# A change to a kernel

A Trainium2 kernel in raw Bass. Each change is traced through the code before it is run; then its result is given, and at the end why.

## The inputs

The reference program's inputs, by name, type and shape:

~~~text
x: float32 [4, 256, 512]
ctx_4096: float32 [4, 1601, 512]
mask_BxSxS2_ff0: float32 [4, 256, 1601]
L0_xattn_wq: float32 [512, 4096]
L0_xattn_wk: float32 [512, 1024]
L0_xattn_wv: float32 [512, 1024]
L0_xattn_wo: float32 [4096, 512]
L0_ffn_gate: float32 [8, 16]
L0_ffn_kernel: float32 [512, 512]
L0_ffn_bias: float32 [512]
L0_ffn_lora_A: float32 [16, 32, 512]
L0_ffn_lora_B: float32 [16, 512, 32]
L0_ffn_lora_A_shared: float32 [32, 512]
L0_ffn_lora_B_shared: float32 [512, 32]
~~~

## The kernel

This version passes the check below. Parts that the changes do not touch are left out, as marked.

~~~python
from contextlib import ExitStack
import concourse.bass as bass
import concourse.mybir as mybir
from concourse.alu_op_type import AluOpType as ALU
F32 = mybir.dt.float32
F32R = mybir.dt.float32r
ACT = mybir.ActivationFunctionType
AX = mybir.AxisListType
P = 128
BATCH, SQ, DM = 4, 256, 512
SK = 1601
HEADS, KVH, DH = 32, 8, 128
HPG = HEADS // KVH
DC = DM // P
QT = SQ // P
NT = BATCH * QT
HW = HPG * P
SKP = SK + 1
KTILES = -(-SK // P)
KREM = SK - (KTILES - 1) * P
KCH = [(0, 402, 402), (402, 400, 400), (802, 400, 400), (1202, 400, 399)]
NCH = len(KCH)
SCH = HPG * NCH
PARTS = [(0, 0), (0, 1), (1, 0)]
RING = 3
TV, TH = -(-KTILES // 4), KTILES + 1
TG = TV + 2 * TH
LORAS, RANK = 16, 32
EPS = 1e-5
# ... lines 30 to 34 left out
    PAIRS = KVH // 2
    with ExitStack() as ctx:
        sb = lambda name, shape, dt=F32: ctx.enter_context(nc.sbuf_tensor(name, shape, dt))
        ps = lambda name: ctx.enter_context(nc.psum_tensor(name, [P, 512], F32))
        ident = sb("q_ident", [P, P])
        xt = sb("q_x", [P, NT, DM])
        xn = sb("q_norm", [P, NT, DM])
        stats = sb("q_stats", [P, NT, 6])
        mean_var = sb("q_mean_var", [P, NT, 2])
        var_eps = sb("q_var_eps", [P, NT])
        minus_half = sb("q_minus_half", [P, NT])
        rstd = sb("q_rstd", [P, NT])
        cos_t = sb("q_cos", [P, 512])
        sin_t = sb("q_sin", [P, 512])
        xT_hl = sb("q_xT_hl", [P, 2, DC, NT * P], F32R)
        w_raw = sb("q_w_raw", [P, 2, DC, HW])
        w_hl = sb("q_w_hl", [P, 2, 2, DC, HW], F32R)
# ... lines 52 to 56 left out
        x_in, tab_in = sem("q_x_in"), sem("q_tab_in")
        w_in = [sem(f"q_w_in{i}") for i in range(2)]
        ident_set, ident_done, half_set = sem("q_ident_set"), sem("q_ident_done"), sem("q_half_set")
        stat_done, aggr_done, veps_done = sem("q_stat_done"), sem("q_aggr_done"), sem("q_veps_done")
        rstd_done, xn_done = sem("q_rstd_done"), sem("q_xn_done")
        t_filled, t_hi, t_lo = sem("q_t_filled"), sem("q_t_hi"), sem("q_t_lo")
        w_hi, w_lo = sem("q_w_hi"), sem("q_w_lo")
# ... lines 64 to 68 left out
        block = ctx.enter_context(nc.Block())
        @block.sync
        def _(sp):
            sp.dma_start(xt[:, :, :], x.rearrange("b (t p) d -> p (b t) d", p=P)).then_inc(x_in, 16)
            sp.dma_start(cos_t[:, :], cos_q).then_inc(tab_in, 16)
            sp.dma_start(sin_t[:, :], sin_q).then_inc(tab_in, 16)
            for s in range(2):
                sp.dma_start(w_raw[:, s, :, :], wq_v[:, :, s * HW:(s + 1) * HW]).then_inc(w_in[s], 16)
            def store(group, s):
                sp.wait_ge(q_lo, (group + 1) * CH + LO_CREDIT)
                sp.dma_start(q_scratch[bass.ds(group, 1), :, :, :].rearrange("o n p w -> p (o n) w").bitcast(F32),
                             q_out[:, s, :, :, :].rearrange("p n h w -> p n (h w)").bitcast(F32)).then_inc(q_stored[s], 16)
            with sp.Fori(0, PAIRS - 1) as pair:
                for s in range(2):
                    group = pair * 2 + s
                    sp.wait_ge(w_lo, group + 1)
                    sp.dma_start(w_raw[:, s, :, :], wq_v[:, :, bass.ds((group + 2) * HW, HW)]).then_inc(w_in[s], 16)
                    store(group, s)
            for s in range(2):
                store(KVH - 2 + s, s)
            for s in range(2):
                sp.wait_ge(q_stored[s], 16 * (PAIRS + 1))
# ... lines 91 to 123 left out
        def _(act):
            for s in range(2):
                act.sem_inc(q_stored[s], 16)
            def weights_hi(group, s, turn):
                act.wait_ge(w_in[s], 16 * (turn + 1))
                act.wait_ge(q_filled, (group - 1) * CH + FILLED_CREDIT)
                act.activation(w_hl[:, s, 0, :, :], w_raw[:, s, :, :], ACT.Copy).then_inc(w_hi, 1)
            def queries_hi(pair, s, last=False):
                group = pair * 2 + s
                act.wait_ge(q_stored[s], 16 * (pair + 1))
                for c in range(CH):
                    hh, tc = divmod(c, 2)
                    if c == CH // 2 and not last:
                        weights_hi(group + 1, 1 - s, pair + s)
                    act.wait_ge(q_sum, group * CH + c + 1)
                    act.activation(q_out[:, s, tc * 4:tc * 4 + 4, 0, hh * P:(hh + 1) * P],
                                   rot[:, c % 2, :].rearrange("p (n q) -> p n q", q=P), ACT.Copy).then_inc(q_hi, 1)
            weights_hi(0, 0, 0)
            for n in range(NT):
                act.wait_ge(t_filled, n + 1)
                act.activation(xT_hl[:, 0, :, n * P:(n + 1) * P],
                               t_bank[n % 2][:, :].rearrange("p (c q) -> p c q", q=P), ACT.Copy).then_inc(t_hi, 1)
            with act.Fori(0, PAIRS - 1) as pair:
                for s in range(2):
                    queries_hi(pair, s)
            queries_hi(PAIRS - 1, 0)
            queries_hi(PAIRS - 1, 1, last=True)
# ... lines 151 to 185 left out
        def _(pe):
            pe.sem_inc(q_filled, FILLED_CREDIT)
            pe.wait_ge(ident_done, 1)
            for n in range(NT):
                pe.wait_ge(xn_done, n + 1)
                if n >= 2:
                    pe.wait_ge(t_lo, n - 1)
                for c in range(DC):
                    last = pe.transpose(t_bank[n % 2][:, c * P:(c + 1) * P], xn[:, n, c * P:(c + 1) * P], ident[:, :])
                last.then_inc(t_filled, 1)
            pe.wait_ge(t_lo, NT)
            with pe.Fori(0, PAIRS) as pair:
                for s in range(2):
                    group = pair * 2 + s
                    pe.wait_ge(w_lo, group + 1)
                    for c in range(CH):
                        hh, tc = divmod(c, 2)
                        bank = q_bank[c % 4]
                        pe.wait_ge(q_mul, group * CH + c - 3 + MUL_CREDIT)
                        steps = [(a, b, k) for a, b in PARTS for k in range(DC)]
                        for a, b, k in steps:
                            last = pe.matmul(bank[:, :], w_hl[:, s, a, k, hh * P:(hh + 1) * P],
                                             xT_hl[:, b, k, tc * 512:(tc + 1) * 512],
                                             start=(a, b, k) == steps[0], stop=(a, b, k) == steps[-1])
                        last.then_inc(q_filled, 1)
def attention_stage(nc, sem, ctx_t, mask, wk, wv, cos_k, sin_k, q_scratch, o_scratch):
    with ExitStack() as ctx:
        sb = lambda name, shape, dt=F32: ctx.enter_context(nc.sbuf_tensor(name, shape, dt))
        ps = lambda name: ctx.enter_context(nc.psum_tensor(name, [P, 512], F32))
        ident = sb("a_ident", [P, P])
# ... lines 216 to 220 left out
        w_raw = sb("a_w_raw", [P, DC, DH])
# ... lines 222 to 244 left out
        ident_set, ident_done = sem("a_ident_set"), sem("a_ident_done")
# ... lines 246 to 250 left out
        w_in = sem("a_w_in")
        wk_hi, wk_lo, wv_hi, wv_lo = sem("a_wk_hi"), sem("a_wk_lo"), sem("a_wv_hi"), sem("a_wv_lo")
        p_filled, vT_done = sem("a_p_filled"), sem("a_vT_done")
        k_mul, k_sum, k_hi, k_lo = sem("a_k_mul"), sem("a_k_sum"), sem("a_k_hi"), sem("a_k_lo")
# ... lines 255 to 263 left out
        VOFF = [TV, 0]
# ... lines 265 to 269 left out
        EXP_PARTS = [(0, 802), (802, SK)]
# ... lines 271 to 291 left out
        block = ctx.enter_context(nc.Block())
        @block.sync
        def _(sp):
# ... lines 295 to 299 left out
            def load_w(w, g):
                sp.dma_start(w_raw[:, :, :], w.rearrange("(c p) n -> p c n", p=P)[:, :, bass.ds(g * DH, DH)]).then_inc(w_in, 16)
# ... lines 302 to 326 left out
            def head(b, g, hg, kind):
                T = t_base(hg)
# ... lines 329 to 361 left out
        def _(pool):
# ... lines 363 to 387 left out
            def head(b, g, hg, kind):
                T = t_base(hg)
# ... lines 390 to 401 left out
        def _(act):
# ... lines 403 to 411 left out
            def high(n, T, t, i):
                act.wait_ge(t_filled, T + i + 1)
                bank, j = t_bank[i % RING], i - VOFF[t]
                if j < -1:
                    act.activation(v_hl[:, 0, 4 * i:4 * i + 4, :], bank[:, :].rearrange("p (j d) -> p j d", d=DH),
                                   ACT.Copy).then_inc(t_hi, 1)
                elif j == -1:
                    act.activation(v_hl[0:KREM, 0, KTILES - 1, :], bank[0:KREM, 0:DH], ACT.Copy).then_inc(t_hi, 1)
                elif j < KTILES:
                    if j >= RING:
                        act.wait_ge(pv_done, n * KTILES + j - RING + 1)
                    rows = key_rows(j)
                    act.activation(pT_hl[0:rows, j % RING, 0, :], bank[0:rows, :], ACT.Copy).then_inc(t_hi, 1)
                else:
                    act.activation(inv_rows[:, :], bank[:, :], ACT.Copy).then_inc(t_hi, 1)
            def half(n, T, t, more, next_b, done=0):
# ... lines 428 to 460 left out
            def head(b, g, hg, kind):
                T = t_base(hg)
# ... lines 463 to 470 left out
        def _(dve):
            def read_scores(n, t, k):
                u, c = divmod(k, NCH)
                start, _, width = KCH[c]
# ... lines 475 to 482 left out
            def context(b, q):
                c, start, real = piece(q)
                dve.wait_ge(ctx_hi, b * PIECES + q + 1)
                dve.tensor_tensor(out=ctxT_hl[:, 1, c, start:start + real], in0=ctx_raw[:, q % 2, 0:real],
                                  in1=ctxT_hl[:, 0, c, start:start + real].bitcast(F32), op=ALU.subtract).then_inc(ctx_lo, 1)
            def low(T, t, i):
                dve.wait_ge(t_hi, T + i + 1)
                bank, j = t_bank[i % RING], i - VOFF[t]
                if j < -1:
                    high, dst = v_hl[:, 0, 4 * i:4 * i + 4, :], v_hl[:, 1, 4 * i:4 * i + 4, :]
                    src = bank[:, :].rearrange("p (j d) -> p j d", d=DH)
                elif j == -1:
                    high, dst = (v_hl[0:KREM, h, KTILES - 1, :] for h in range(2))
                    src = bank[0:KREM, 0:DH]
                else:
                    high, dst = (pT_hl[0:key_rows(j), j % RING, h, :] for h in range(2))
                    src = bank[0:key_rows(j), :]
                dve.tensor_tensor(out=dst, in0=src, in1=high.bitcast(F32), op=ALU.subtract).then_inc(t_lo, 1)
            def half(n, T, t, more, hg, b, next_b, done=0):
                for i in range(done, 2):
                    low(T, t, i)
                if more:
                    dve.wait_ge(mask_in[1 - t], 16 * ((next_b if t == 1 and next_b is not None else b) + 1))
                for i in range(STEPS[t]):
# ... lines 507 to 511 left out
                    if t == 0 and next_b is not None and i < PIECES:
                        context(next_b, i)
                    if i == SUM_AT:
                        dve.wait_ge(exp_done, (n + 1) * HPG * 2)
                        dve.tensor_tensor(out=row_sum[:, :], in0=part_sum[:, t, :, 0], in1=part_sum[:, t, :, 1],
                                          op=ALU.add).then_inc(sum_done, 1)
# ... lines 518 to 524 left out
            def keys(hg, T=None):
                for c, (start, width, _) in enumerate(KCH):
                    i = hg * NCH + c
                    if c == NCH - 1 and T is not None:
                        low(T, 1, 0)
                        low(T, 1, 1)
                    bank, r = p_bank[c % 2], c % 2
                    dve.wait_ge(p_filled, hg * 2 * NCH + c + 1)
                    if T is not None or c >= 2:
                        dve.wait_ge(k_lo, i - 1)
                    cols = slice(start, start + width)
                    dve.tensor_tensor(out=rot[0:64, r, 0:width], in0=bank[64:128, 0:width], in1=sin_t[64:128, cols], op=ALU.mult)
                    dve.tensor_tensor(out=rot[64:128, r, 0:width], in0=bank[0:64, 0:width], in1=sin_t[0:64, cols], op=ALU.mult)
                    dve.tensor_tensor(out=straight[:, r, 0:width], in0=bank[:, 0:width], in1=cos_t[:, cols], op=ALU.mult).then_inc(k_mul, 1)
                    dve.wait_ge(k_mul, i + 1)
                    dve.tensor_tensor(out=rot[:, r, 0:width], in0=rot[:, r, 0:width], in1=straight[:, r, 0:width],
                                      op=ALU.add).then_inc(k_sum, 1)
            def prologue():
                dve.sem_inc(s_read, READ_CREDIT)
                dve.sem_inc(t_lo, TURN_CREDIT)
# ... lines 545 to 551 left out
            def head(b, g, hg, kind):
                T = t_base(hg)
                next_b = b + 1 if kind == "next batch" else None
                half(hg * 2, T, 0, True, hg, b, next_b)
                if kind != "end":
                    keys(hg + 1, T + TV + TH)
                half(hg * 2 + 1, T + TV + TH, 1, kind != "end", hg, b, next_b, done=2 if kind != "end" else 0)
            over_heads(dve, prologue, head)
        @block.tensor
        def _(pe):
            def project(w_hl, bank, start, width):
                steps = [(a, b, k) for a, b in PARTS for k in range(DC)]
                for a, b, k in steps:
                    last = pe.matmul(bank[:, 0:width], w_hl[:, a, k, :], ctxT_hl[:, b, k, start:start + width],
                                     start=(a, b, k) == steps[0], stop=(a, b, k) == steps[-1])
                last.then_inc(p_filled, 1)
            def keys(hg, b, T=None):
                pe.wait_ge(wk_lo, hg + 1)
                pe.wait_ge(ctx_lo, (b + 1) * PIECES)
                for c, (start, width, _) in enumerate(KCH):
                    if c == NCH - 1 and T is not None:
# ... lines 573 to 577 left out
            def values(hg):
                pe.wait_ge(wv_lo, hg + 1)
                for c, (start, width, _) in enumerate(KCH):
# ... lines 581 to 585 left out
            def scores(n, t, k):
                u, c = divmod(k, NCH)
                start, width, _ = KCH[c]
                pe.wait_ge(s_read, n * SCH + k - 1 + READ_CREDIT)
                for i, (a, b) in enumerate(PARTS):
                    last = pe.matmul(s_bank[k % 2][:, 0:width], qT_hl[:, t, a, u * P:(u + 1) * P],
                                     kT_hl[:, b, start:start + width], start=i == 0, stop=i == 2)
                last.then_inc(s_filled, 1)
            def fill(n, T, t, i, hg):
                pe.wait_ge(t_lo, T + max(0, i - RING + 1))
                bank, j = t_bank[i % RING], i - VOFF[t]
                if j < 0:
                    tiles = range(4 * i, min(4 * i + 4, KTILES))
                    pe.wait_ge(vT_done, hg * NCH + sum(start < (tiles[-1] + 1) * P for start, _, _ in KCH))
                    for v in tiles:
                        rows = key_rows(v)
                        last = pe.transpose(bank[0:rows, (v % 4) * P:(v % 4 + 1) * P], vT[:, v * P:v * P + rows], ident[:, :])
                elif j < KTILES:
                    if j == 0:
                        pe.wait_ge(exp_done, (n + 1) * HPG * 2)
                    rows = key_rows(j)
                    for u in range(HPG):
                        last = pe.transpose(bank[0:rows, u * P:(u + 1) * P], probs[:, t, u, j * P:j * P + rows], ident[:, :])
                else:
                    pe.wait_ge(wide_done, n + 1)
                    for u in range(HPG):
                        last = pe.transpose(bank[:, u * P:(u + 1) * P], inv_wide[:, u, :], ident[:, :])
                last.then_inc(t_filled, 1)
            def half(n, T, t, more, hg, done=0):
                for i in range(done, 2):
                    fill(n, T, t, i, hg)
                for i in range(STEPS[t]):
                    if i + 2 <= STEPS[t]:
                        fill(n, T, t, i + 2, hg)
                    if more:
                        for k in chunks_at[t][i]:
                            if k == 0:
                                pe.wait_ge(q_in[1 - t], 16 * (hg + 1 + t))
                            if t == 1 and k < NCH:
                                pe.wait_ge(k_lo, (hg + 1) * NCH + k + 1)
                            scores(n + 1, 1 - t, k)
                    j = i - VOFF[t]
                    if j >= 0:
                        rows = key_rows(j)
                        pe.wait_ge(t_lo, T + i + 1)
                        for p, (a, b) in enumerate(PARTS):
                            last = pe.matmul(o_bank[:, :], v_hl[0:rows, a, j, :], pT_hl[0:rows, j % RING, b, :],
                                             start=j == 0 and p == 0, stop=j == KTILES - 1 and p == 2)
                        last.then_inc(pv_done, 1)
            def prologue():
                pe.sem_inc(t_filled, TURN_CREDIT)
                pe.wait_ge(ident_done, 1)
                pe.wait_ge(pad_set, 1)
                keys(0, 0)
                pe.wait_ge(q_in[0], 16)
                pe.wait_ge(k_lo, NCH)
                for k in range(SCH):
                    scores(0, 0, k)
            def head(b, g, hg, kind):
                T = t_base(hg)
                values(hg)
                half(hg * 2, T, 0, True, hg)
                if kind != "end":
# ... lines 649 to 656 stand in the diff
        w_hl = sb("p_w_hl", [P, 2, 2, HPG, DM], F32R)
# ... lines 658 to 795 stand in the diff
        def _(pool):
            pool.memset(ident[:, :], 0.0).then_inc(ident_set, 1)
            pool.memset(minus_half[:, :], -0.5).then_inc(half_set, 1)
# ... lines 799 to 846 stand in the diff
                dve.tensor_copy(diag[rows, :], ident[rows, rows]).then_inc(diag_done, 1)
            dve.wait_ge(diag_done, APK)
            dve.wait_ge(gates_in, 16 * APK)
# ... lines 850 to 931 stand in the diff
        sem = lambda name: ctx.enter_context(nc.semaphore(name))
        q_scratch = nc.dram_tensor("q_scratch", (KVH, NT, P, 2 * HW), F32R, kind="Internal").ap()
# ... lines 934 to 942 stand in the diff
    angle = np.arange(SKP, dtype=f)[None, :] * inv_freq[:, None]
    cos, sin = np.cos(angle.astype(np.float64)), np.sin(angle.astype(np.float64))
    cos, sin = np.concatenate([cos, cos]), np.concatenate([sin, -sin])
    scale = 1.0 / np.sqrt(float(DH))
    q = lambda a: np.tile(a[:, :SQ] * scale, (1, 512 // SQ)).astype(f)
    return q(cos), q(sin), cos.astype(f), sin.astype(f)
_INS = ["x", "ctx_4096", "mask_BxSxS2_ff0", "L0_xattn_wq", "L0_xattn_wk", "L0_xattn_wv", "L0_xattn_wo",
        "L0_ffn_gate", "L0_ffn_kernel", "L0_ffn_bias", "L0_ffn_lora_A", "L0_ffn_lora_B",
        "L0_ffn_lora_A_shared", "L0_ffn_lora_B_shared"]
_TABLES = ["cos_q", "sin_q", "cos_k", "sin_k"]
def kernel(**inputs):
    import numpy as np
    import concourse.bacc as bacc
    from concourse.bass_utils import run_bass_kernel_spmd
    nc = bacc.Bacc("TRN2", target_bir_lowering=False, num_devices=1)
# ... lines 958 to 960 left out
    for name, a in named:
        arrays[f"in_{name}"] = a
        args.append(nc.dram_tensor(f"in_{name}", a.shape, mybir.dt.from_np(a.dtype), kind="ExternalInput").ap())
    args.append(nc.dram_tensor("out", (BATCH, SQ, DM), F32, kind="ExternalOutput").ap())
    program(nc, *args)
    r = run_bass_kernel_spmd(nc, [arrays], core_ids=[0])
    return r.results[0]["out"]
~~~

## The check

Each version is built for the chip and then run in the instruction-level simulator with its race detector on. The run must end, and the outputs must be finite and agree with the reference within bounds. A version can fail by a data race, a semaphore race, a deadlock, NaN or inf, wrong values, a read of memory that it has not written, or a refusal by the build. The simulator fills memory that was never written with NaN and refuses most reads of bytes that still belong to an earlier tile.

## Change 1, to the kernel above

~~~diff
--- before.py
+++ after.py
@@ -649,8 +649,12 @@
                     keys(hg + 1, b + 1 if kind == "next batch" else b, T + TV + TH)
                 half(hg * 2 + 1, T + TV + TH, 1, kind != "end", hg, done=2 if kind != "end" else 0)
             over_heads(pe, prologue, head)
-def projection_stage(nc, sem, x, wo, o_scratch, x2):
-    PAIRS = KVH // 2
+def output_stage(nc, sem, x, wo, kern, bias, gate_t, lora_a, lora_b_t, a_shared_t, b_shared_t, o_scratch, out):
+    NK = LORAS * RANK // P
+    APK = P // RANK
+    ORDER = [4, 5, 6, 7, 0, 1, 2, 3]
+    HALF = NT // 2
+    LAST = KVH - 1
     with ExitStack() as ctx:
         sb = lambda name, shape, dt=F32: ctx.enter_context(nc.sbuf_tensor(name, shape, dt))
         w_raw = sb("p_w_raw", [P, 2, HPG, DM])
@@ -658,138 +662,88 @@
         o_raw = sb("p_o_raw", [P, 2, NT, HW])
         o_hl = sb("p_o_hl", [P, 2, 2, NT, HW], F32R)
         xt = sb("p_x", [P, NT, DM])
+        ident = sb("p_ident", [P, P])
+        diag = sb("p_diag", [P, RANK])
+        bias_rows = sb("p_bias", [P, DM])
+        gates = sb("p_gates", [P, NK, NT])
+        G = sb("p_G", [P, NK, NT, RANK])
+        asT_raw = sb("p_asT_raw", [P, DC, RANK])
+        bsT_raw = sb("p_bsT_raw", [RANK, DM])
+        asT_hl = sb("p_asT_hl", [P, 2, DC, RANK], F32R)
+        bsT_hl = sb("p_bsT_hl", [RANK, 2, DM], F32R)
+        aT_hl = sb("p_aT_hl", [P, 2, DC, NT * RANK], F32R)
+        bT_hl = sb("p_bT_hl", [P, 2, 2, DM], F32R)
+        stats = sb("p_stats", [P, NT, 6])
+        mean_var = sb("p_mean_var", [P, NT, 2])
+        var_eps = sb("p_var_eps", [P, NT])
+        minus_half = sb("p_minus_half", [P, 1])
+        rstd = sb("p_rstd", [P, NT])
+        a_raw = o_raw[:, 1, 0:HALF, :]
+        bT_raw = o_raw[:, 1, HALF:NT, :]
+        xn = o_raw[:, 0, :, :]
+        y = o_raw[:, 1, :, :]
+        xT_hl = o_hl[:, 0, :, :, :]
+        k_hl = w_hl[:, 0, :, :, :]
+        ax_hl = w_hl[:, 1, :, 0:2, :]
+        axs_hl = w_hl[0:RANK, 1, :, 2:4, :]
         acc = [ctx.enter_context(nc.psum_tensor(f"p_acc{n}", [P, DM], F32)) for n in range(NT)]
-        x_in = sem("p_x_in")
+        x_in, bias_in, gates_in, lora_in = sem("p_x_in"), sem("p_bias_in"), sem("p_gates_in"), sem("p_lora_in")
         w_in = [sem(f"p_w_in{s}") for s in range(2)]
         o_in = [sem(f"p_o_in{s}") for s in range(2)]
+        ident_set, ident_done, half_set, zeroed = sem("p_ident_set"), sem("p_ident_done"), sem("p_half_set"), sem("p_zeroed")
+        diag_done, G_done = sem("p_diag_done"), sem("p_G_done")
+        shared_hi, shared_lo = sem("p_shared_hi"), sem("p_shared_lo")
+        lora_filled, lora_hi, lora_lo = sem("p_lora_filled"), sem("p_lora_hi"), sem("p_lora_lo")
         w_hi, w_lo, o_hi, o_lo = sem("p_w_hi"), sem("p_w_lo"), sem("p_o_hi"), sem("p_o_lo")
-        group_done = sem("p_group_done")
-        x2_done = sem("p_x2_done")
-        GROUP_CREDIT = 2
-        wo_v = wo.rearrange("(g h p) n -> g p h n", p=P, h=HPG)
+        tile_done = sem("p_tile_done")
+        x2_done, stat_done, aggr_done, veps_done = sem("p_x2_done"), sem("p_stat_done"), sem("p_aggr_done"), sem("p_veps_done")
+        rstd_done, xn_done, xb_done = sem("p_rstd_done"), sem("p_xn_done"), sem("p_xb_done")
+        xT_filled, xT_hi, xT_lo = sem("p_xT_filled"), sem("p_xT_hi"), sem("p_xT_lo")
+        ax_filled, ax_hi, ax_lo = sem("p_ax_filled"), sem("p_ax_hi"), sem("p_ax_lo")
+        y_filled, y_done, stored = sem("p_y_filled"), sem("p_y_done"), sem("p_stored")
+        def lora_fills():
+            for i in range(2):
+                yield acc[i][:, :].rearrange("p (c m) -> p c m", c=2), [aT_hl[:, h, 2 * i:2 * i + 2, :] for h in range(2)]
+            for i in range(2):
+                yield acc[2 + i][:, :], [bT_hl[:, h, i, :] for h in range(2)]
+        def ax_fills(half):
+            for q in range(APK):
+                rows, cols = slice(q * RANK, (q + 1) * RANK), slice(q * P, (q + 1) * P)
+                yield acc[0][rows, cols], [ax_hl[rows, h, half, cols] for h in range(2)]
+            yield acc[1][0:RANK, :], [axs_hl[:, h, half, :] for h in range(2)]
+        AX_PARTS = APK + 1
+        Y_BANK = [2, 3, 4, 5, 6, 7, 0, 1]
         block = ctx.enter_context(nc.Block())
         @block.sync
         def _(sp):
-            def load(group, s):
-                sp.dma_start(w_raw[:, s, :, :], wo_v[bass.ds(group, 1), :, :, :].rearrange("o p h n -> (o p) h n")).then_inc(w_in[s], 16)
+            def load_w(src, s):
+                sp.dma_start(w_raw[:, s, :, :], src).then_inc(w_in[s], 16)
+            def load_group(group, s):
+                load_w(wo.rearrange("(g h p) n -> g p h n", p=P, h=HPG)[bass.ds(group, 1), :, :, :].rearrange("o p h n -> (o p) h n"), s)
                 sp.dma_start(o_raw[:, s, :, :], o_scratch[bass.ds(group, 1), :, :, :].rearrange("o n p w -> p (o n) w")).then_inc(o_in[s], 16)
-            for s in range(2):
-                load(s, s)
-            sp.dma_start(xt[:, :, :], x.rearrange("b (t p) d -> p (b t) d", p=P)).then_inc(x_in, 16)
-            with sp.Fori(0, PAIRS - 1) as pair:
-                for s in range(2):
-                    group = pair * 2 + s
-                    sp.wait_ge(w_lo, group + 1)
-                    sp.wait_ge(o_lo, group + 1)
-                    load(group + 2, s)
-        @block.scalar
-        def _(act):
-            with act.Fori(0, PAIRS) as pair:
-                for s in range(2):
-                    group = pair * 2 + s
-                    act.wait_ge(group_done, group - 1 + GROUP_CREDIT)
-                    act.wait_ge(w_in[s], 16 * (pair + 1))
-                    act.activation(w_hl[:, s, 0, :, :], w_raw[:, s, :, :], ACT.Copy).then_inc(w_hi, 1)
-                    act.wait_ge(o_in[s], 16 * (pair + 1))
-                    act.activation(o_hl[:, s, 0, :, :], o_raw[:, s, :, :], ACT.Copy).then_inc(o_hi, 1)
-        @block.gpsimd
-        def _(pool):
-            with pool.Fori(0, PAIRS) as pair:
-                for s in range(2):
-                    pool.wait_ge(w_hi, pair * 2 + s + 1)
-                    pool.tensor_tensor(out=w_hl[:, s, 1, :, :], in0=w_raw[:, s, :, :],
-                                       in1=w_hl[:, s, 0, :, :].bitcast(F32), op=ALU.subtract).then_inc(w_lo, 1)
-        @block.vector
-        def _(dve):
-            with dve.Fori(0, PAIRS) as pair:
-                for s in range(2):
-                    dve.wait_ge(o_hi, pair * 2 + s + 1)
-                    dve.tensor_tensor(out=o_hl[:, s, 1, :, :], in0=o_raw[:, s, :, :],
-                                      in1=o_hl[:, s, 0, :, :].bitcast(F32), op=ALU.subtract).then_inc(o_lo, 1)
-            dve.wait_ge(x_in, 16)
-            dve.wait_ge(group_done, KVH + GROUP_CREDIT)
-            for n in range(NT):
-                dve.tensor_tensor(out=x2[:, n, :], in0=acc[n][:, :], in1=xt[:, n, :], op=ALU.add).then_inc(x2_done, 1)
-            dve.wait_ge(x2_done, NT)
-        @block.tensor
-        def _(pe):
-            pe.sem_inc(group_done, GROUP_CREDIT)
-            def group(pair, s, first=False, final=False):
-                pe.wait_ge(w_lo, pair * 2 + s + 1)
-                pe.wait_ge(o_lo, pair * 2 + s + 1)
-                for hh in range(HPG):
-                    for n in range(NT):
-                        for i, (a, b) in enumerate(PARTS):
-                            last = pe.matmul(acc[n][:, :], o_hl[:, s, a, n, hh * P:(hh + 1) * P], w_hl[:, s, b, hh, :],
-                                             start=first and hh == 0 and i == 0, stop=final and hh == HPG - 1 and i == 2)
-                last.then_inc(group_done, 1)
-            group(0, 0, first=True)
-            group(0, 1)
-            with pe.Fori(1, PAIRS - 1) as pair:
-                for s in range(2):
-                    group(pair, s)
-            group(PAIRS - 1, 0)
-            group(PAIRS - 1, 1, final=True)
-def dense_stage(nc, sem, kern, bias, gate_t, lora_a, lora_b_t, a_shared_t, b_shared_t, x2, out):
-    NK = LORAS * RANK // P
-    APK = P // RANK
-    with ExitStack() as ctx:
-        sb = lambda name, shape, dt=F32: ctx.enter_context(nc.sbuf_tensor(name, shape, dt))
-        ident = sb("d_ident", [P, P])
-        diag = sb("d_diag", [P, RANK])
-        k_raw = sb("d_k_raw", [P, DC, DM])
-        k_hl = sb("d_k_hl", [P, 2, DC, DM], F32R)
-        bias_rows = sb("d_bias", [P, DM])
-        x2_bias = sb("d_x2_bias", [P, NT, DM])
-        a_raw = sb("d_a_raw", [P, NK, DM])
-        asT_raw = sb("d_asT_raw", [P, DC, RANK])
-        bsT_raw = sb("d_bsT_raw", [RANK, DM])
-        gates = sb("d_gates", [P, NK, NT])
-        G = sb("d_G", [P, NK, NT, RANK])
-        bT = sb("d_bT", [P, NK, DM])
-        asT_hl = sb("d_asT_hl", [P, 2, DC, RANK], F32R)
-        bs_hl = sb("d_bs_hl", [RANK, 2, DM], F32R)
-        aT_hl = sb("d_aT_hl", [P, 2, DC, NT * RANK], F32R)
-        b_hl = sb("d_b_hl", [P, 2, 2, DM], F32R)
-        stats = sb("d_stats", [P, NT, 6])
-        mean_var = sb("d_mean_var", [P, NT, 2])
-        var_eps = sb("d_var_eps", [P, NT])
-        minus_half = sb("d_minus_half", [P, NT])
-        rstd = sb("d_rstd", [P, NT])
-        xn = sb("d_norm", [P, NT, DM])
-        xT_hl = sb("d_xT_hl", [P, 2, DC, NT * P], F32R)
-        ax_hl = sb("d_ax_hl", [P, 2, NT, P], F32R)
-        axs_hl = sb("d_axs_hl", [RANK, 2, NT * P], F32R)
-        y = sb("d_y", [P, NT, DM])
-        bank = [ctx.enter_context(nc.psum_tensor(f"d_b{i}", [P, DM], F32)) for i in range(4)]
-        y_bank = [ctx.enter_context(nc.psum_tensor(f"d_y{i}", [P, DM], F32)) for i in range(4)]
-        lora_in, gates_in = sem("d_lora_in"), sem("d_gates_in")
-        k_in, bias_in = sem("d_k_in"), sem("d_bias_in")
-        ident_set, ident_done, half_set, zeroed = sem("d_ident_set"), sem("d_ident_done"), sem("d_half_set"), sem("d_zeroed")
-        diag_done, G_done = sem("d_diag_done"), sem("d_G_done")
-        k_hi, k_lo, xb_done = sem("d_k_hi"), sem("d_k_lo"), sem("d_xb_done")
-        stat_done, aggr_done, veps_done = sem("d_stat_done"), sem("d_aggr_done"), sem("d_veps_done")
-        rstd_done, xn_done = sem("d_rstd_done"), sem("d_xn_done")
-        shared_hi, shared_lo = sem("d_shared_hi"), sem("d_shared_lo")
-        filled, hi, lo = sem("d_filled"), sem("d_hi"), sem("d_lo")
-        y_filled, y_done, stored = sem("d_y_filled"), sem("d_y_done"), sem("d_stored")
-        F_AT, F_B, F_XT, F_AX, F_AXS = 0, 2, 4, 12, 14
-        block = ctx.enter_context(nc.Block())
-        @block.sync
-        def _(sp):
             for n in range(APK):
                 sp.dma_start(gates[n * RANK:(n + 1) * RANK, :, :],
                              gate_t.rearrange("(k n) b -> n k b", n=APK)[n:n + 1, :, :].to_broadcast([RANK, NK, NT])
                              ).then_inc(gates_in, 16)
-            sp.dma_start(bT[:, :, :], lora_b_t.rearrange("n r o -> (n r) o").rearrange("(k p) o -> p k o", p=P)).then_inc(lora_in, 16)
-            sp.dma_start(a_raw[:, :, :], lora_a.rearrange("n r i -> (n r) i").rearrange("(k p) i -> p k i", p=P)).then_inc(lora_in, 16)
+            sp.dma_start(a_raw, lora_a.rearrange("n r i -> (n r) i").rearrange("(k p) i -> p k i", p=P)).then_inc(lora_in, 16)
+            sp.dma_start(bT_raw, lora_b_t.rearrange("n r o -> (n r) o").rearrange("(k p) o -> p k o", p=P)).then_inc(lora_in, 16)
+            load_group(0, 0)
             sp.dma_start(asT_raw[:, :, :], a_shared_t.rearrange("(c p) r -> p c r", p=P)).then_inc(lora_in, 16)
             sp.dma_start(bsT_raw[:, :], b_shared_t).then_inc(lora_in, 16)
-            sp.dma_start(k_raw[:, :, :], kern.rearrange("(c p) n -> p c n", p=P)).then_inc(k_in, 16)
+            sp.wait_ge(lora_filled, 4)
+            load_group(1, 1)
+            sp.dma_start(xt[:, :, :], x.rearrange("b (t p) d -> p (b t) d", p=P)).then_inc(x_in, 16)
             sp.dma_start(bias_rows[:, :], bias.rearrange("(o n) -> o n", o=1).to_broadcast([P, DM])).then_inc(bias_in, 16)
+            with sp.Fori(0, KVH // 2 - 1) as pair:
+                for s in range(2):
+                    sp.wait_ge(w_lo, pair * 2 + s + 1)
+                    sp.wait_ge(o_lo, (pair * 2 + s + 1) * 2)
+                    load_group(pair * 2 + s + 2, s)
+            sp.wait_ge(w_lo, LAST)
+            load_w(kern.rearrange("(c p) n -> p c n", p=P), 0)
             out_v = out.rearrange("b (t p) d -> (b t) p d", p=P)
-            for n in range(NT):
-                sp.wait_ge(y_done, n + 1)
+            for i, n in enumerate(ORDER):
+                sp.wait_ge(y_done, i + 1)
                 sp.dma_start(out_v[n, :, :], y[:, n, :]).then_inc(stored, 16)
             sp.wait_ge(stored, 16 * NT)
         @block.gpsimd
@@ -799,48 +753,70 @@
             pool.wait_ge(ident_set, 1)
             pool.affine_select(out=ident[:, :], in_=ident[:, :], compare_op=ALU.not_equal, fill=1.0,
                                base=0, pattern=[[-1, P]], channel_multiplier=1).then_inc(ident_done, 1)
-            pool.memset(ax_hl[:, :, :, :].bitcast(F32), 0.0).then_inc(zeroed, 1)
             pool.wait_ge(half_set, 1)
-            pool.wait_ge(veps_done, 1)
-            pool.tensor_tensor(out=rstd[:, :], in0=var_eps[:, :], in1=minus_half[:, :], op=ALU.pow).then_inc(rstd_done, 1)
-            pool.wait_ge(k_hi, 1)
-            pool.tensor_tensor(out=k_hl[:, 1, :, :], in0=k_raw[:, :, :], in1=k_hl[:, 0, :, :].bitcast(F32), op=ALU.subtract).then_inc(k_lo, 1)
             pool.wait_ge(bias_in, 16)
-            for n in range(NT):
-                pool.tensor_tensor(out=x2_bias[:, n, :], in0=x2[:, n, :], in1=bias_rows[:, :], op=ALU.add).then_inc(xb_done, 1)
-        def drains():
-            for i in range(2):
-                yield F_AT + i, bank[(F_AT + i) % 4][:, :].rearrange("p (c m) -> p c m", c=2), [aT_hl[:, h, 2 * i:2 * i + 2, :] for h in range(2)]
-            for i in range(2):
-                yield F_B + i, bank[(F_B + i) % 4][:, :], [b_hl[:, h, i, :] for h in range(2)]
-            for n in range(NT):
-                yield F_XT + n, bank[(F_XT + n) % 4][:, :].rearrange("p (c q) -> p c q", q=P), [xT_hl[:, h, :, n * P:(n + 1) * P] for h in range(2)]
-            for i in range(2):
-                for q in range(APK):
-                    rows = slice(q * RANK, (q + 1) * RANK)
-                    yield F_AX + i, bank[(F_AX + i) % 4][rows, q * P:(q + 1) * P], [ax_hl[rows, h, 4 * i + q, :] for h in range(2)]
-            for i in range(2):
-                yield F_AXS + i, bank[(F_AXS + i) % 4][0:RANK, :], [axs_hl[:, h, 512 * i:512 * (i + 1)] for h in range(2)]
+            def add_bias(i):
+                pool.wait_ge(xn_done, i + 1)
+                n = ORDER[i]
+                pool.tensor_tensor(out=xt[:, n, :], in0=xt[:, n, :], in1=bias_rows[:, :], op=ALU.add).then_inc(xb_done, 1)
+            for i, n in enumerate(ORDER):
+                pool.wait_ge(veps_done, i + 1)
+                pool.tensor_tensor(out=rstd[:, n:n + 1], in0=var_eps[:, n:n + 1], in1=minus_half[:, :], op=ALU.pow).then_inc(rstd_done, 1)
+                if i >= 2:
+                    add_bias(i - 2)
+            pool.wait_ge(tile_done, KVH * NT)
+            pool.memset(ax_hl.bitcast(F32), 0.0).then_inc(zeroed, 1)
+            add_bias(NT - 2)
+            add_bias(NT - 1)
         @block.scalar
         def _(act):
-            act.wait_ge(k_in, 16)
-            act.activation(k_hl[:, 0, :, :], k_raw[:, :, :], ACT.Copy).then_inc(k_hi, 1)
+            def high(src, dst, done):
+                act.activation(dst, src, ACT.Copy).then_inc(done, 1)
+            def weights(group, s, turn, free=None):
+                if free is not None:
+                    act.wait_ge(tile_done, free)
+                act.wait_ge(w_in[s], 16 * (turn + 1))
+                high(w_raw[:, s, :, :], w_hl[:, s, 0, :, :], w_hi)
+            def heads(s, turn):
+                act.wait_ge(o_in[s], 16 * (turn + 1))
+                for tiles in (slice(HALF, NT), slice(0, HALF)):
+                    high(o_raw[:, s, tiles, :], o_hl[:, s, 0, tiles, :], o_hi)
+            weights(0, 0, 0)
+            heads(0, 0)
+            for i, (src, (dst, _)) in enumerate(lora_fills()):
+                act.wait_ge(lora_filled, i + 1)
+                high(src, dst, lora_hi)
             act.wait_ge(lora_in, 16 * 4)
-            act.activation(asT_hl[:, 0, :, :], asT_raw[:, :, :], ACT.Copy).then_inc(shared_hi, 1)
-            act.activation(bs_hl[:, 0, :], bsT_raw[:, :], ACT.Copy).then_inc(shared_hi, 1)
-            act.wait_ge(zeroed, 1)
-            for f, src, (high, _) in drains():
-                act.wait_ge(filled, f + 1)
-                act.activation(high, src, ACT.Copy).then_inc(hi, 1)
+            high(asT_raw[:, :, :], asT_hl[:, 0, :, :], shared_hi)
+            high(bsT_raw[:, :], bsT_hl[:, 0, :], shared_hi)
+            weights(1, 1, 0)
+            heads(1, 0)
+            with act.Fori(1, KVH // 2) as pair:
+                for s in range(2):
+                    weights(pair * 2 + s, s, pair, (pair * 2 + s - 1) * NT)
+                    heads(s, pair)
+            weights(KVH, 0, KVH // 2, LAST * NT)
+            for i, n in enumerate(ORDER):
+                act.wait_ge(xT_filled, i + 1)
+                high(acc[n][:, :], xT_hl[:, 0, n, :], xT_hi)
+                if i == HALF + 1:
+                    act.wait_ge(zeroed, 1)
+                    for p, (src, (dst, _)) in enumerate(ax_fills(1)):
+                        act.wait_ge(ax_filled, 1 + p // APK)
+                        high(src, dst, ax_hi)
+            for p, (src, (dst, _)) in enumerate(ax_fills(0)):
+                act.wait_ge(ax_filled, 3 + p // APK)
+                high(src, dst, ax_hi)
         @block.vector
         def _(dve):
-            for n in range(NT):
-                dve.bn_stats(stats[:, n, :], x2[:, n, :]).then_inc(stat_done, 1)
-            for n in range(NT):
-                dve.wait_ge(stat_done, n + 1)
-                dve.bn_aggr(mean_var[:, n, :], stats[:, n, :]).then_inc(aggr_done, 1)
-            dve.wait_ge(aggr_done, NT)
-            dve.tensor_scalar(var_eps[:, :], mean_var[:, :, 1], EPS, None, ALU.add).then_inc(veps_done, 1)
+            def low(raw, parts, done):
+                dve.tensor_tensor(out=parts[1], in0=raw, in1=parts[0].bitcast(F32), op=ALU.subtract).then_inc(done, 1)
+            def group(g, s):
+                dve.wait_ge(w_hi, g + 1)
+                low(w_raw[:, s, :, :], [w_hl[:, s, h, :, :] for h in range(2)], w_lo)
+                for i, tiles in enumerate((slice(HALF, NT), slice(0, HALF))):
+                    dve.wait_ge(o_hi, 2 * g + i + 1)
+                    low(o_raw[:, s, tiles, :], [o_hl[:, s, h, tiles, :] for h in range(2)], o_lo)
             dve.wait_ge(ident_done, 1)
             for n in range(APK):
                 rows = slice(n * RANK, (n + 1) * RANK)
@@ -850,82 +826,146 @@
             dve.tensor_tensor(out=G[:, :, :, :].rearrange("p k b r -> p (k b) r"),
                               in0=gates[:, :, :].rearrange("p k b -> p (k b)").unsqueeze(2).to_broadcast([P, NK * NT, RANK]),
                               in1=diag[:, :].unsqueeze(1).to_broadcast([P, NK * NT, RANK]), op=ALU.mult).then_inc(G_done, 1)
+            group(0, 0)
+            for i, (src, parts) in enumerate(lora_fills()):
+                dve.wait_ge(lora_hi, i + 1)
+                low(src, parts, lora_lo)
             dve.wait_ge(shared_hi, 2)
-            dve.tensor_tensor(out=asT_hl[:, 1, :, :], in0=asT_raw[:, :, :], in1=asT_hl[:, 0, :, :].bitcast(F32), op=ALU.subtract).then_inc(shared_lo, 1)
-            dve.tensor_tensor(out=bs_hl[:, 1, :], in0=bsT_raw[:, :], in1=bs_hl[:, 0, :].bitcast(F32), op=ALU.subtract).then_inc(shared_lo, 1)
-            dve.wait_ge(rstd_done, 1)
-            for n in range(NT):
-                dve.tensor_scalar(xn[:, n, :], x2[:, n, :], mean_var[:, n, 0:1], rstd[:, n:n + 1],
+            low(asT_raw[:, :, :], [asT_hl[:, h, :, :] for h in range(2)], shared_lo)
+            low(bsT_raw[:, :], [bsT_hl[:, h, :] for h in range(2)], shared_lo)
+            group(1, 1)
+            with dve.Fori(1, KVH // 2) as pair:
+                for s in range(2):
+                    group(pair * 2 + s, s)
+            def norm_start(i):
+                n = ORDER[i]
+                dve.wait_ge(tile_done, LAST * NT + i + 1)
+                dve.tensor_tensor(out=xt[:, n, :], in0=acc[n][:, :], in1=xt[:, n, :], op=ALU.add).then_inc(x2_done, 1)
+                dve.wait_ge(x2_done, i + 1)
+                dve.bn_stats(stats[:, n, :], xt[:, n, :]).then_inc(stat_done, 1)
+                dve.wait_ge(stat_done, i + 1)
+                dve.bn_aggr(mean_var[:, n, :], stats[:, n, :]).then_inc(aggr_done, 1)
+                dve.wait_ge(aggr_done, i + 1)
+                dve.tensor_scalar(var_eps[:, n:n + 1], mean_var[:, n, 1:2], EPS, None, ALU.add).then_inc(veps_done, 1)
+            def norm_end(i):
+                n = ORDER[i]
+                dve.wait_ge(rstd_done, i + 1)
+                dve.tensor_scalar(xn[:, n, :], xt[:, n, :], mean_var[:, n, 0:1], rstd[:, n:n + 1],
                                   ALU.subtract, ALU.mult).then_inc(xn_done, 1)
-            for i, (f, src, (high, low)) in enumerate(drains()):
-                dve.wait_ge(hi, i + 1)
-                ins = dve.tensor_tensor(out=low, in0=src, in1=high.bitcast(F32), op=ALU.subtract)
-                if f not in (F_AX, F_AX + 1) or (i - F_AX) % APK == APK - 1:
-                    ins.then_inc(lo, 1)
-            for n in range(NT):
-                dve.wait_ge(y_filled, n + 1)
-                dve.wait_ge(xb_done, n + 1)
-                dve.tensor_tensor(out=y[:, n, :], in0=y_bank[n % 4][:, :], in1=x2_bias[:, n, :], op=ALU.add).then_inc(y_done, 1)
+            def turned_low(i):
+                n = ORDER[i]
+                dve.wait_ge(xT_hi, i + 1)
+                low(acc[n][:, :], [xT_hl[:, h, n, :] for h in range(2)], xT_lo)
+            def ax_low(half, first):
+                for p, (src, parts) in enumerate(ax_fills(half)):
+                    dve.wait_ge(ax_hi, first + p + 1)
+                    low(src, parts, ax_lo)
+            dve.wait_ge(x_in, 16)
+            for i in range(NT + 3):
+                if i < NT:
+                    norm_start(i)
+                if 1 <= i < NT + 1:
+                    norm_end(i - 1)
+                if i == NT:
+                    dve.wait_ge(w_hi, KVH + 1)
+                    low(w_raw[:, 0, :, :], [k_hl[:, h, :, :] for h in range(2)], w_lo)
+                if i >= 3:
+                    turned_low(i - 3)
+                    if i - 3 == HALF + 1:
+                        ax_low(1, 0)
+            ax_low(0, AX_PARTS)
+            for i, n in enumerate(ORDER):
+                dve.wait_ge(y_filled, i + 1)
+                dve.wait_ge(xb_done, i + 1)
+                dve.tensor_tensor(out=y[:, n, :], in0=acc[Y_BANK[i]][:, :], in1=xt[:, n, :], op=ALU.add).then_inc(y_done, 1)
         @block.tensor
         def _(pe):
-            def free(f):
-                if f >= 4:
-                    pe.wait_ge(lo, f - 3)
             def three(dst, stationary, moving, start=True, stop=True):
                 for i, (a, b) in enumerate(PARTS):
                     last = pe.matmul(dst, stationary(a), moving(b), start=start and i == 0, stop=stop and i == 2)
                 return last
-            pe.wait_ge(ident_done, 1)
-            pe.wait_ge(lora_in, 16 * 4)
+            def tile(g, s, i, first=False, final=False):
+                n = ORDER[i]
+                if i == 0:
+                    pe.wait_ge(w_lo, g + 1)
+                if i % HALF == 0:
+                    pe.wait_ge(o_lo, 2 * g + 1 + i // HALF)
+                if first and i == HALF:
+                    pe.wait_ge(lora_lo, 4)
+                for hh in range(HPG):
+                    last = three(acc[n][:, :], lambda h: o_hl[:, s, h, n, hh * P:(hh + 1) * P],
+                                 lambda h: w_hl[:, s, h, hh, :], start=first and hh == 0, stop=final and hh == HPG - 1)
+                last.then_inc(tile_done, 1)
+            def turn(i):
+                n = ORDER[i]
+                pe.wait_ge(xn_done, i + 1)
+                for c in range(DC):
+                    last = pe.transpose(acc[n][:, c * P:(c + 1) * P], xn[:, n, c * P:(c + 1) * P], ident[:, :])
+                last.then_inc(xT_filled, 1)
+            def ax(half, turned, drained):
+                pe.wait_ge(xT_lo, turned)
+                if drained:
+                    pe.wait_ge(ax_lo, drained)
+                tiles = slice(half * HALF, (half + 1) * HALF)
+                for c in range(DC):
+                    last = three(acc[0][:, :], lambda h: aT_hl[:, h, c, half * P:(half + 1) * P],
+                                 lambda h: xT_hl[:, h, tiles, c * P:(c + 1) * P], start=c == 0, stop=c == DC - 1)
+                last.then_inc(ax_filled, 1)
+                for c in range(DC):
+                    last = three(acc[1][0:RANK, :], lambda h: asT_hl[:, h, c, :],
+                                 lambda h: xT_hl[:, h, tiles, c * P:(c + 1) * P], start=c == 0, stop=c == DC - 1)
+                last.then_inc(ax_filled, 1)
+            def results(i):
+                n, bank = ORDER[i], acc[Y_BANK[i]]
+                if i == 0:
+                    pe.wait_ge(w_lo, KVH + 1)
+                pe.wait_ge(xT_lo, NT)
+                if Y_BANK[i] < 2:
+                    pe.wait_ge(ax_lo, 2 * AX_PARTS)
+                for c in range(DC):
+                    three(bank[:, :], lambda h: xT_hl[:, h, n, c * P:(c + 1) * P], lambda h: k_hl[:, h, c, :],
+                          start=c == 0, stop=False)
+                half, cols = n // HALF, slice(n % HALF * P, (n % HALF + 1) * P)
+                pe.wait_ge(ax_lo, AX_PARTS * (i // HALF + 1))
+                three(bank[:, :], lambda h: ax_hl[:, h, half, cols], lambda h: bT_hl[:, h, half, :], start=False, stop=False)
+                last = three(bank[:, :], lambda h: axs_hl[:, h, half, cols], lambda h: bsT_hl[:, h, :], start=False)
+                last.then_inc(y_filled, 1)
+            pe.wait_ge(lora_in, 16 * 2)
             pe.wait_ge(G_done, 1)
             for i in range(2):
-                free(F_AT + i)
                 for cc in range(2):
                     c = 2 * i + cc
                     for k in range(NK):
-                        last = pe.matmul(bank[(F_AT + i) % 4][:, cc * 256:(cc + 1) * 256], a_raw[:, k, c * P:(c + 1) * P],
+                        last = pe.matmul(acc[i][:, cc * 256:(cc + 1) * 256], a_raw[:, k, c * P:(c + 1) * P],
                                          G[:, k, :, :].rearrange("p b r -> p (b r)"), start=k == 0, stop=k == NK - 1)
-                last.then_inc(filled, 1)
+                last.then_inc(lora_filled, 1)
             for i in range(2):
-                free(F_B + i)
                 for k in range(NK):
-                    last = pe.matmul(bank[(F_B + i) % 4][:, :], G[:, k, i * APK:(i + 1) * APK, :].rearrange("p b r -> p (b r)"),
-                                     bT[:, k, :], start=k == 0, stop=k == NK - 1)
-                last.then_inc(filled, 1)
-            for n in range(NT):
-                pe.wait_ge(xn_done, n + 1)
-                free(F_XT + n)
-                for c in range(DC):
-                    last = pe.transpose(bank[(F_XT + n) % 4][:, c * P:(c + 1) * P], xn[:, n, c * P:(c + 1) * P], ident[:, :])
-                last.then_inc(filled, 1)
-            for i in range(2):
-                pe.wait_ge(lo, F_XT + 4 * i + 4)
-                free(F_AX + i)
-                for c in range(DC):
-                    last = three(bank[(F_AX + i) % 4][:, :], lambda h: aT_hl[:, h, c, i * P:(i + 1) * P],
-                                 lambda h: xT_hl[:, h, c, 512 * i:512 * (i + 1)], start=c == 0, stop=c == DC - 1)
-                last.then_inc(filled, 1)
-            for i in range(2):
-                free(F_AXS + i)
-                for c in range(DC):
-                    last = three(bank[(F_AXS + i) % 4][0:RANK, :], lambda h: asT_hl[:, h, c, :],
-                                 lambda h: xT_hl[:, h, c, 512 * i:512 * (i + 1)], start=c == 0, stop=c == DC - 1)
-                last.then_inc(filled, 1)
-            pe.wait_ge(k_lo, 1)
+                    last = pe.matmul(acc[2 + i][:, :], G[:, k, i * APK:(i + 1) * APK, :].rearrange("p b r -> p (b r)"),
+                                     bT_raw[:, k, :], start=k == 0, stop=k == NK - 1)
+                last.then_inc(lora_filled, 1)
+            for s in range(2):
+                for i in range(NT):
+                    tile(s, s, i, first=s == 0)
+            with pe.Fori(1, KVH // 2 - 1) as pair:
+                for s in range(2):
+                    for i in range(NT):
+                        tile(pair * 2 + s, s, i)
+            for i in range(NT):
+                tile(LAST - 1, 0, i)
+            for i in range(NT):
+                tile(LAST, 1, i, final=True)
+                if i >= 2:
+                    turn(i - 2)
             pe.wait_ge(shared_lo, 2)
-            for n in range(NT):
-                if n >= 4:
-                    pe.wait_ge(y_done, n - 3)
-                if n == 0:
-                    pe.wait_ge(lo, F_AXS + 1)
-                if n == 4:
-                    pe.wait_ge(lo, F_AXS + 2)
-                tile = slice(n * P, (n + 1) * P)
-                for c in range(DC):
-                    three(y_bank[n % 4][:, :], lambda h: xT_hl[:, h, c, tile], lambda h: k_hl[:, h, c, :], start=c == 0, stop=False)
-                three(y_bank[n % 4][:, :], lambda h: ax_hl[:, h, n, :], lambda h: b_hl[:, h, n // 4, :], start=False, stop=False)
-                last = three(y_bank[n % 4][:, :], lambda h: axs_hl[:, h, tile], lambda h: bs_hl[:, h, :], start=False)
-                last.then_inc(y_filled, 1)
+            ax(1, HALF, 0)
+            turn(NT - 2)
+            turn(NT - 1)
+            for i in range(HALF - 2):
+                results(i)
+            ax(0, NT, AX_PARTS)
+            for i in range(HALF - 2, NT):
+                results(i)
 def program(nc, x, ctx_t, mask, wq, wk, wv, wo, gate_t, kern, bias, lora_a, lora_b_t, a_shared_t, b_shared_t,
             cos_q, sin_q, cos_k, sin_k, out):
     with ExitStack() as ctx:
@@ -934,9 +974,7 @@
         o_scratch = nc.dram_tensor("o_scratch", (KVH, NT, P, HW), F32, kind="Internal").ap()
         query_stage(nc, sem, x, wq, cos_q, sin_q, q_scratch)
         attention_stage(nc, sem, ctx_t, mask, wk, wv, cos_k, sin_k, q_scratch, o_scratch)
-        x2 = ctx.enter_context(nc.sbuf_tensor("x2", [P, NT, DM], F32))
-        projection_stage(nc, sem, x, wo, o_scratch, x2)
-        dense_stage(nc, sem, kern, bias, gate_t, lora_a, lora_b_t, a_shared_t, b_shared_t, x2, out)
+        output_stage(nc, sem, x, wo, kern, bias, gate_t, lora_a, lora_b_t, a_shared_t, b_shared_t, o_scratch, out)
 def rotary_tables(np):
     f = np.float32
     inv_freq = f(1.0) / np.power(f(10000.0), np.arange(0, DH, 2, dtype=f) / f(DH))
~~~

### Trace

1. The hunks in order.
- The stage header merges projection and dense into `output_stage`, with `ORDER = [4,5,6,7,0,1,2,3]`, HALF=4, LAST=7.
- Allocations: views alias `o_raw`, `o_hl` and `w_hl` (`a_raw`, `bT_raw`, `xn`, `y`, `xT_hl`, `k_hl`, `ax_hl`, `axs_hl`). The eight `acc` banks serve every phase. New semaphores include `tile_done`, `xT_*`, `ax_*` and `lora_*`.
- Sync: adapters load first into `o_raw` slot 1, then group 0, the shared adapters, and group 1 after `lora_filled` 4.
- Pool: ident, per-tile rstd, bias added into `xt`, late memset of `ax_hl`.
- Scalar and vector: high and low splits of weights, heads, lora, turned tiles and ax.
- Tensor: lora fills, tiles, turns, `ax`, `results`.
- `program`: `x2` and two stage calls become one call.

2. Space. `w_raw` 16384, `w_hl` 32768, `o_raw` 32768, `o_hl` 65536 and `xt` 16384 make 163840 B. The small tensors add about 31300 B, giving about 195140 B of about 208 KiB. It fits. PSUM is 8 tensors of 2 KiB, exactly eight banks. Semaphores go from 37 to 40 in these stages, a small growth.

3. Adapter loads. SP issues `a_raw` and `bT_raw`, each with `.then_inc(lora_in, 16)`, then `load_group(0, 0)`, then `asT_raw` and `bsT_raw`, again each with `.then_inc(lora_in, 16)`. No wait stands between these issues; the first is `sp.wait_ge(lora_filled, 4)`, after all four. PE waits `pe.wait_ge(lora_in, 16 * 2)` and then reads `a_raw[:, k, ...]` and `bT_raw[:, k, :]`. The total of the semaphore is 64. Which increments can make 32? `a_raw` plus `bT_raw` is the intended pair, but `asT_raw` plus `bsT_raw` also gives 32, as do mixed engine shares of all four. The transfers of `a_raw` and `bT_raw` are 1 MiB each; `asT_raw` and `bsT_raw` are 64 KiB each.

4. Does the single SP queue order those completions? The Trainium skill on DMA says completion is not FIFO per issuing engine, and that DMAs in flight sharing a semaphore can fill one another's count, leaving stale data at an intermediate wait. `bsT_raw` has 32 partitions, so its share per engine also differs from those of the large loads.

5. Does another PE wait close it? `pe.wait_ge(G_done, 1)` follows `gates_in` 64 and the diag copies, none of which concerns `a_raw`. Scalar's `act.wait_ge(lora_in, 16 * 4)` is for the shared pair and comes after `lora_filled` waits, so it does not guard PE. The removed PE wait was for `16 * 4`, the whole total. The new one is partial and open: different increments can meet it.

6. Reuse of slot 1 of `o_raw`: group 1 loads after `lora_filled` 4, when PE has read both raw views. Closed. Lora fills use acc[0..3], while the first tiles use banks 4 to 7; `if first and i == HALF: pe.wait_ge(lora_lo, 4)` guards acc[0..3]. Closed.

7. Group loop. `load_group(g+2, s)` waits `w_lo` g+1 and `o_lo` 2(g+1), two increments per group. For g=0: 1 and 2. For g=5: 6 and 12. Scalar's `weights(2, 0, 1, 8)` waits `tile_done` 8, group 0 finished; `weights(7, 1, 3, 48)` waits for group 5. Each `w_in[s]` has one load in flight. For the kernel matrix SP waits `w_lo` 7, so group 6 has left `w_raw` slot 0; scalar waits `tile_done` 56 and `w_in[0]` 80. The fifth slot-0 load is indeed the kernel matrix. Closed.

8. Aliases at the tail. `xn` in `o_raw` slot 0 is first written after `tile_done` 57, when group 6 has been split and consumed. `xT_hl` in `o_hl` slot 0 is written after `xT_filled` 1, past group 6's matmuls. `ax_hl` is cleared after `tile_done` 64, and scalar's writes wait `zeroed`. The closing line is `pool.wait_ge(tile_done, KVH * NT)`.

9. Turned tiles. The PE tail runs tiles 0 to 7 with `turn(i - 2)`, so turns 0 to 5 are issued; turns 4 and 5 write acc[0] and acc[1]. Next comes `ax(1, HALF, 0)`, which waits `xT_lo` 4 and writes acc[0] with start. Has acc[0] been drained? Its drain is scalar `high(acc[0])` at i=4 and vector `turned_low(4)`, which raises `xT_lo` to 5. The 4 comes from `turned_low(3)`, in vector trip i=6. `turned_low(4)` comes in trip 7, after `norm_start(7)` and `norm_end(6)`.

10. Other guards on that write: `xn_done` 6 from `turn(5)` comes before `turned_low(3)` in trip 6, and `shared_lo` 2 is early. Neither orders the reads of acc[0] or acc[1]. So PE may write acc[0] before `turned_low(4)` reads it, on the same bank and quadrants, a second real fault. Its consequence is a PSUM data race, later in the run.

11. Progress check. Scalar drains ax half 1 after high i=5, waiting `zeroed` and `ax_filled` 1 and 2. Pool reaches the memset after rstd for i=7 and `tile_done` 64, which needs no ax result. Vector's `ax_low(1, 0)` sits after `turned_low(5)` in trip 8, past the last `norm_end`. `results(0)` waits `w_lo` 9, raised in trip 8, and `xT_lo` 8. No cycle appears.

12. Last results. Banks 0 and 1 wait `ax_lo` 10. Banks 2 to 7 are free after `xT_lo` 8. `ax(0, NT, AX_PARTS)` waits `ax_lo` 5. `xt` gains bias only after `xn_done`, and `y` waits `xb_done`. Closed.

13. Weighing. Two faults stand. The partial wait on `lora_in` is PE's first wait in the stage, and four unordered DMAs can meet it. The undrained acc[0] at `ax(1, HALF, 0)` comes only at the tail. The earlier one is a wait that different increments can satisfy, so a semaphore race is forecast, with a data race next in rank.

Verdict before the run: it fails with a semaphore race (chance of passing: 4 in 100).

### Result

The version failed with a semaphore race.

~~~text
SemaphoreRace: PE (I-7389) waits for semaphore $165 p_lora_in >= 32, which can be met by SP (I-6962) (incremented it to 16), SP (I-6963) (incremented it to 32) and also by SP (I-6966) (incremented it to 48), SP (I-6967) (incremented it to 64): on hardware the wait may pass after either.
~~~

## Trying a fix

Steps 3 to 5 found it: PE's `p_lora_in >= 32` needs I-6962 and I-6963, `a_raw` and `bT_raw`, but I-6966 and I-6967, the shared adapters, also raise $165. The shared loads need their own semaphore. The patch also closes step 10's undrained acc[0] and acc[1].

~~~diff
--- before.py
+++ after.py
@@ -689,4 +689,5 @@
         acc = [ctx.enter_context(nc.psum_tensor(f"p_acc{n}", [P, DM], F32)) for n in range(NT)]
         x_in, bias_in, gates_in, lora_in = sem("p_x_in"), sem("p_bias_in"), sem("p_gates_in"), sem("p_lora_in")
+        shared_in = sem("p_shared_in")
         w_in = [sem(f"p_w_in{s}") for s in range(2)]
         o_in = [sem(f"p_o_in{s}") for s in range(2)]
@@ -729,6 +730,6 @@
             sp.dma_start(bT_raw, lora_b_t.rearrange("n r o -> (n r) o").rearrange("(k p) o -> p k o", p=P)).then_inc(lora_in, 16)
             load_group(0, 0)
-            sp.dma_start(asT_raw[:, :, :], a_shared_t.rearrange("(c p) r -> p c r", p=P)).then_inc(lora_in, 16)
-            sp.dma_start(bsT_raw[:, :], b_shared_t).then_inc(lora_in, 16)
+            sp.dma_start(asT_raw[:, :, :], a_shared_t.rearrange("(c p) r -> p c r", p=P)).then_inc(shared_in, 16)
+            sp.dma_start(bsT_raw[:, :], b_shared_t).then_inc(shared_in, 16)
             sp.wait_ge(lora_filled, 4)
             load_group(1, 1)
@@ -787,5 +788,5 @@
                 act.wait_ge(lora_filled, i + 1)
                 high(src, dst, lora_hi)
-            act.wait_ge(lora_in, 16 * 4)
+            act.wait_ge(shared_in, 16 * 2)
             high(asT_raw[:, :, :], asT_hl[:, 0, :, :], shared_hi)
             high(bsT_raw[:, :], bsT_hl[:, 0, :], shared_hi)
@@ -959,5 +960,5 @@
                     turn(i - 2)
             pe.wait_ge(shared_lo, 2)
-            ax(1, HALF, 0)
+            ax(1, HALF + 2, 0)
             turn(NT - 2)
             turn(NT - 1)
~~~

PE's 32 becomes the whole of `lora_in`, and Scalar's 32 the whole of `shared_in`, so no other increment can meet either wait. `xT_lo` 6 implies that `turned_low(4)` and `turned_low(5)` have read acc[0] and acc[1]. Both precede `ax_low(1, 0)` and of PE's turns need only 0 to 5, issued before `ax`, so no cycle forms. One more semaphore is a small cost; an unseen fault at the tail is the remaining risk. Chance of passing: 88 in 100.

The patched version passed the check.

The pass confirms the patched version; it was not run on a chip. The patch cures the named fault: each of the two semaphores is now waited for at its whole total. No run tested the `ax(1, HALF + 2, 0)` hunk alone. It orders one step more than acc[0] needs: that bank needs only `xT_lo` 5, yet its first matmul now waits for 6, which acc[1] needs.

## Why change 1 failed

The deciding rule is the Trainium skill's on DMA: completion is not FIFO per issuing engine, and loads in flight that share a semaphore can fill one another's count. Before the change, Scalar and PE both waited for `16 * 4`, which only all four loads can make. By that same page a chip could be harmed too: PE could multiply adapter bytes that have not landed (not run).

For acc[0] and acc[1] the rule is that a bank may be overwritten only after its last reader has been waited for.

The trace in hindsight. The forecast was right. Steps 3 to 5 decided it, and they hold. The recount agrees: 195140 B, 37 to 40 semaphores (41 in the patched version), `tile_done` 48 for group 5, `w_in[0]` 80.

Steps 9 and 10 named a second fault, which the message does not report. By the code it is real: turned tiles 4 and 5 raise `xT_lo` to 5 and 6, and the wait was for 4. The patched version waits for 6. No run had the first fault mended and this one left in, so none shows the PSUM race.

To carry over. When a wait on a DMA semaphore counts only a part of its total, check whether every other load raising that semaphore is ordered after the wait, or after the completion of the loads that the wait counts; if not, the wait does not prove that the loads it counts have landed.
